# A change to a kernel

A Trainium2 kernel in raw Bass. Each change is traced through the code before it is run; then its result is given, and at the end why.

## The inputs

The reference program's inputs, by name, type and shape:

~~~text
x: float32 [6250, 96]
src: int32 [200000]
dst: int32 [200000]
edge_attr_96: float32 [200000, 96]
L0_gnn_W_edge: float32 [96, 96]
L0_gnn_b_edge: float32 [96]
L0_gnn_eps: float32 []
L0_gnn_W1: float32 [96, 96]
L0_gnn_b1: float32 [96]
L0_gnn_W2: float32 [96, 96]
L0_gnn_b2: float32 [96]
L1_gnn_W: float32 [96, 96]
L1_gnn_b: float32 [96]
~~~

## The kernel

This version passes the check below. Parts that the changes do not touch are left out, as marked.

~~~python
from contextlib import ExitStack
import math
import numpy as np
import concourse.bass as bass
from concourse import mybir
F32 = mybir.dt.float32
F16 = mybir.dt.float16
I16 = mybir.dt.int16
I32 = mybir.dt.int32
ALU = mybir.AluOpType
ACT = mybir.ActivationFunctionType
AX = mybir.AxisListType
P = 128
N = 6250
E = 200000
D = 96
NP = 125
NJ = N // NP
LN_EPS = 1e-5
MSG_EPS = 1e-7
T = 8
CE = T * P
T_END = -(-E // P) % T
NS = 4
RS = 8
IS = 16
NC = -(-E // (CE * NS)) * NS
HC = NC // 2
WIN = 128
WIN_LOG2 = 7
WN = 8
WC = WN * NJ
NB = -(-N // P)
BW = P // WN
BU = 6
FEAT = 5760
DB = 36
GB = NB - DB
FETCH = [20, 20, 20, 19, 19, 19, 19, 19, 18, 18, 18, 18, 15]
FETCH_AT = [sum(FETCH[:g]) for g in range(GB + 1)]
LEAD = 6
ORDER = []
for d in range(DB):
    ORDER.append(d)
    ORDER.extend(DB + g for g in range(GB) if LEAD + 5 * g // 2 == d + 1)
assert len(ORDER) == NB
EPAD = P * max(FETCH)
NE = 4
HIGH_ON_ACT = (2, 4)
NW2 = 2
NWIN = NB * BW
NPAD = NB * P - 1
NW = NPAD + 1 + WIN
MAXWIN = NW // WIN + 1
NT = NC * T
QT = -(-NT // P)
SC = 12
NSTEP = NC * SC
assert NSTEP > NT + NWIN - 1
GS = 3
GC = SC // GS
CB = 4
PW = 2
NPAIR = NWIN // PW
PB = CB // PW
OB = 4
SB = 392
assert NPAIR == SB and NPAIR % OB == 0
KEPT = DB * BW // PW
assert KEPT % OB == 0
MW = 20
assert MW >= SC + GC + 2
MS = 5
LO_SCALE = 2048.0
P_SCALE = 0.25
COUNT_MAX = 2048.0
JG = 5
NG = NJ // JG
UC = 250
UP = UC // NJ
HB = 4
TH = T // 2
NU = 5
UN = NJ // NU
AU = 7
EVEN = NP // 16 * 16
def gnn_kernel(nc, x, src, dst, tile_src, tile_dst, edge_t, edge_ends, w_edge_t, b_edge, eps,
               w1_t, b1, w2_t, b2, wg, bg, out):
    table0 = nc.dram_tensor("table0", (N, D), F32, kind="Internal").ap()
    table1 = nc.dram_tensor("table1", (N, 2 * D), F32, kind="Internal").ap()
    residual = nc.dram_tensor("residual", (N, D), F32, kind="Internal").ap()
    counts = nc.dram_tensor("counts", (P, NWIN, WC), F16, kind="Internal").ap()
    with ExitStack() as ctx:
        def sb(name, shape, dt=F32):
            return ctx.enter_context(nc.sbuf_tensor(name, shape, dt))
        def sem(name):
            return ctx.enter_context(nc.semaphore(name))
        xs = sb("xs", [NP, NJ, D])
        features_buf = sb("features_buf", [P, NJ * D])
        hs = features_buf[0:NP, :].rearrange("p (j d) -> p j d", d=D)
        planes = sb("planes", [P, 2 * NW])
        acc = planes[0:D, :].rearrange("f (a n) -> f a n", a=2)
        zone = sb("zone", [P, NS * CE + SC * WC // 2])
        rows_buf = sb("rows_buf", [P, BW * WC])
        onehot = sb("onehot", [P, 2, T, WIN])
        onehot_x = sb("onehot_x", [P, T, WIN])
        index = sb("index", [P, IS, T], I32)
        dstf = sb("dstf", [P, NC * T])
        first_bc = sb("first_bc", [P, NC])
        rel_x = sb("rel_x", [P, T])
        win_step = sb("win_step", [P, MAXWIN])
        iota_w = sb("iota_w", [P, WIN])
        iota_c = sb("iota_c", [P, WC], I16)
        ident = sb("ident", [P, P])
        upper = sb("upper", [P, P])
        ones = sb("ones", [P, P])
        ones16 = sb("ones16", [P, P], F16)
        zeros = sb("zeros", [P, WC])
        iota_i = sb("iota_i", [P, P], I32)
        iota_d = sb("iota_d", [P, P], I32)
        iota_ti = sb("iota_ti", [P, QT], I32)
        iota_t = sb("iota_t", [P, QT])
        step_i = sb("step_i", [P, MAXWIN], I32)
        span = sb("span", [P, 2, NC])
        ends = sb("ends", [HC, 2, 2])
        dspan = sb("dspan", [HC, 2])
        ispan = sb("ispan", [HC, 2], I32)
        more_i = sb("more_i", [HC, 2], I32)
        more = sb("more", [HC, 2])
        diag = sb("diag", [HC, 2, HC])
        meta = sb("meta", [1, NC, MW], I32)
        tail = sb("tail", [1, NC + 1, 3], I32)
        ready = sb("ready", [1, NPAIR], I32)
        tstat = sb("tstat", [P, 3, QT])
        tstat_i = sb("tstat_i", [P, 3, QT], I32)
        tile_win = sb("tile_win", [P, 3, QT])
        disorder = sb("disorder", [P, QT])
# ... lines 138 to 143 left out
        most_over = sb("most_over", [1, 1])
        block_start = sb("block_start", [1, NB], I32)
        fetch_ends = sb("fetch_ends", [P, 2, FETCH_AT[GB]], I32)
        fetch_at = sb("fetch_at", [P, FETCH_AT[GB]])
        reach = sb("reach", [P, QT])
        last_win = sb("last_win", [P, QT])
        row_sum = sb("row_sum", [P, NPAIR])
        fast = sb("fast", [1, 1], I32)
        exp_bias = sb("exp_bias", [P, 1])
        wet = sb("wet", [P, D])
# ... lines 154 to 169 left out
        rows = rows_buf[:, 0:RS * T * D].rearrange("p (s t d) -> p s t d", s=RS, t=T)
# ... lines 171 to 188 left out
        after = flat_hot[:, NSTEP // 2 + SB:NSTEP // 2 + SB + P]
# ... lines 190 to 196 left out
        HJ = NJ // 2
# ... lines 198 to 208 left out
        ps = ctx.enter_context(nc.psum_tensor("ps", [P, 8, 512], F32))
# ... lines 210 to 228 left out
        bias_added = sem("bias_added")
        table_out = sem("table_out")
        span_ready = sem("span_ready")
        span_turned = sem("span_turned")
# ... lines 233 to 244 left out
        mask_used = sem("mask_used")
        tile_ps = sem("tile_ps")
        part_ps = sem("part_ps")
        ready_ps = sem("ready_ps")
        part_out = sem("part_out")
        epsp_ready = sem("epsp_ready")
        turned = sem("turned")
        turned_out = sem("turned_out")
        hidden_ps = sem("hidden_ps")
        hidden_out = sem("hidden_out")
        node_ps = sem("node_ps")
        node_out = sem("node_out")
        fast_ready = sem("fast_ready")
        update_ready = sem("update_ready")
        out_done = sem("out_done")
        vchain = sem("vchain")
        gathers_begun = sem("gathers_begun")
        iota_moved = sem("iota_moved")
        index_in = [sem(f"index_in{h}") for h in range(2)]
        edges_in = [sem(f"edges_in{h}") for h in range(2)]
        rows_in = [sem(f"rows_in{u}") for u in range(RS)]
        x_index = [sem(f"x_index{h}") for h in range(2)]
        x_rows = [sem(f"x_rows{u}") for u in range(NS)]
        ea_done = sem("ea_done")
        add_done = sem("add_done")
        msg_done = sem("msg_done")
        onehot_done = sem("onehot_done")
        sum_done = sem("sum_done")
        acc_done = sem("acc_done")
        layer_summed = sem("layer_summed")
        x_first = [sem(f"x_first{l}") for l in range(2)]
        x_onehot = [sem(f"x_onehot{l}") for l in range(2)]
        x_sum = [sem(f"x_sum{l}") for l in range(2)]
        x_acc = [sem(f"x_acc{l}") for l in range(2)]
        row_done = sem("row_done")
        pair_done = sem("pair_done")
        step_done = sem("step_done")
        moved = sem("moved")
        cleared = sem("cleared")
        first_clear = sem("first_clear")
        stored = [sem(f"stored{u}") for u in range(OB)]
        logit_ready = sem("logit_ready")
        exp_ready = sem("exp_ready")
# ... lines 288 to 316 left out
        final_out = [sem(f"final_out{u}") for u in range(BU)]
        def load(engine, row, lo, n, most):
            regs = [engine.alloc_register(engine_name(engine) + f"_reg{k}") for k in range(n)]
            engine.reg_load(regs, row[0:1, bass.ds(lo, n)])
            values = [engine.snap(r, min_val=0, max_val=m) for r, m in zip(regs, most)]
            for r in regs:
                engine.free_register(r)
            return values
        def at_least_zero(engine, value, most):
            reg = engine.alloc_register(engine_name(engine) + "_low")
            engine.reg_alu(reg, value, 0, ALU.max)
            bounded = engine.snap(reg, min_val=0, max_val=most)
            engine.free_register(reg)
            return bounded
        names = [0]
        def engine_name(engine):
            names[0] += 1
            return f"meta{names[0]}"
        flat_meta = meta[:, :, :].rearrange("a c m -> a (c m)")
        flat_tail = tail[:, :, :].rearrange("a c m -> a (c m)")
        def by_column(buf):
            return buf.rearrange("f (p j) -> f j p", j=NJ)
        def turned_group(dest, g):
            return [(by_column(dest)[:, g * JG + j0:g * JG + j0 + n, :],
                     ps[0:D, 2 * (g % 2) + b, 0:n * P].rearrange("f (j p) -> f j p", p=P)[:, :, 0:NP])
                    for b, j0, n in ((0, 0, 4), (1, 4, 1))]
        def fast_of(engine):
            engine.wait_ge(fast_ready, 1)
            return engine.value_load(fast[0:1, 0:1], min_val=0, max_val=1)
        def tile_groups(b):
            return range(max(0, b * SB - NWIN) // P, min(QT, (b * SB + SB - 1) // P + 1))
        def by_tile(buf, dt):
            return buf.bitcast(dt).rearrange("p (q e) -> p q e", q=QT)
        def fetched_before(g):
            return 16 * sum(FETCH[g % 2:g:2])
        weighted, own_rows = table1.bitcast(F16), table0
        def wait_high(engine, u):
            on_act = u in HIGH_ON_ACT
            engine.wait_ge(exp_high[on_act], sum((v in HIGH_ON_ACT) == on_act for v in range(u + 1)))
# ... lines 356 to 358 left out
        def _(sp):
            def load_index(c, half):
                u = half * (IS // 2)
                sp.dma_start(index[:, u:u + IS // 2, :].rearrange("p s t -> p (s t)"),
                             src[:, bass.ds(c * T, T * IS // 2)]).then_inc(index_in[half], 16)
            def load_edges(c, half):
                u = half * (NS // 2)
                sp.dma_start(edges[0:D, u:u + NS // 2, :].rearrange("f s e -> f (s e)"),
                             edge_t[:, bass.ds(c * CE, CE * NS // 2)]).then_inc(edges_in[half], 16)
            nodes = x.rearrange("(p j) d -> p j d", j=NJ)
            for u in range(NU):
                for part in (slice(0, EVEN), slice(EVEN, NP)):
                    sp.dma_start(xs[part, units[u], :], nodes[part, units[u], :]).then_inc(x_in[u], 16)
            sp.wait_ge(x_in[NU - 2], 32)
            sp.dma_start(dstf[:, :].bitcast(I32), dst).then_inc(dst_in, 16)
            for half in range(2):
                load_index(half * (IS // 2), half)
            sp.dma_start(t_dst.bitcast(I32), tile_dst).then_inc(tile_dst_in, 16)
            sp.dma_start(t_src.bitcast(I32), tile_src).then_inc(tile_src_in, 16)
            for buf, w in ((wet[0:D, :], w_edge_t), (w1s[:, :], w1_t), (w2s[:, :], w2_t), (bias2[:, :], b2.to_broadcast([NP, D])),
                           (wgs[0:D, :], wg), (wgs[D:D + 1, :], bg), (b1c[:, :], b1)):
                sp.dma_start(buf, w).then_inc(w_in, 16)
            sp.dma_start(epsc[:, :], eps.to_broadcast([D, 1])).then_inc(w_in, 16)
            sp.wait_ge(bias_row, 1)
            sp.dma_start(wet[D:D + 1, :], b_edge).then_inc(w_in, 16)
            for half in range(2):
                load_edges(half * NS // 2, half)
            def edges_after(c, half):
                sp.wait_ge(ea_done, c + 2)
                load_edges(c + NS, half)
            def index_after(c, half):
                sp.wait_ge(add_done, c + 2 * RS)
                load_index(c + IS, half)
            with sp.Fori(0, NC // IS - 1) as i:
                for u in range(0, IS, 2):
                    edges_after(i * IS + u, u // 2 % 2)
                    if u % RS == RS - 2:
                        index_after(i * IS + (u + 2 - RS), u // RS)
            for c in range(NC - IS - NS, NC - NS, 2):
                edges_after(c, c // 2 % 2)
                if c == NC - NS - IS + RS - 2:
                    index_after(c + 2 - RS, 0)
            with sp.If(fast_of(sp) > 0):
                def block_load(b):
                    sp.dma_start(blocks[b % 3], counts[:, b * BW:(b + 1) * BW, :].rearrange("p w c -> p (w c)")
                                 ).then_inc(block_in[b % 3], 16)
                def own_store(u):
                    sp.wait_ge(features, NU + u + 1)
                    for part in (slice(0, EVEN), slice(EVEN, NP)):
                        sp.dma_start(own_rows.rearrange("(p j) d -> p j d", j=NJ)[part, units[u], :],
                                     hs[part, units[u], :]).then_inc(own_out, 16)
                def weighted_store(u):
                    wait_high(sp, u)
                    sp.wait_ge(exp_low, u + 1)
                    sp.wait_ge(weighted_high, u + 1)
                    sp.wait_ge(parts_ready, u + 1)
                    for part in (slice(0, EVEN), slice(EVEN, NP)):
                        sp.dma_start(weighted.rearrange("(p j) d -> p j d", j=NJ)[part, units[u], :],
                                     table16[part, units[u], :]).then_inc(weighted_out, 16)
                block_load(0)
                sp.wait_ge(starts_ready, 1)
                for g, start in enumerate(load(sp, block_start, DB, GB, [E] * GB)):
                    n = FETCH[g]
                    sp.dma_start(fetch_ends[:, :, FETCH_AT[g]:FETCH_AT[g] + n],
                                 edge_ends[:, bass.ds(start, P * n)].rearrange("e (p k) -> p e k", k=n)
                                 ).then_inc(fetch_in, 16)
                sp.wait_ge(node_out, NG)
# ... lines 426 to 443 left out
                for b in range(3, DB):
                    sp.wait_ge(block_ps, 2 + ORDER.index(b - 3) + 1)
                    block_load(b)
            with sp.Else():
# ... lines 448 to 455 left out
        def _(pool):
# ... lines 457 to 462 left out
            nc.gpsimd.memset(ones16[:, :], 1.0).then_inc(filled, 1)
            nc.gpsimd.iota(iota_s, pattern=[[1, NSTEP]], base=0, channel_multiplier=0,
                           allow_small_or_imprecise_dtypes=True).then_inc(iota_ready, 1)
            nc.gpsimd.iota(iota_c[:, :], pattern=[[1, WC]], base=0, channel_multiplier=0,
                           allow_small_or_imprecise_dtypes=True).then_inc(iota_ready, 1)
            nc.gpsimd.memset(zeros[:, :], 0.0).then_inc(filled, 1)
            pool.wait_ge(filled, 3)
            pool.wait_ge(iota_ready, 6)
            nc.gpsimd.memset(node_t[D:P, :, :], 1.0).then_inc(filled, 1)
            pool.wait_ge(scaled, NU)
            nc.gpsimd.memset(zone[D:P, 0:NS * CE], 1.0).then_inc(filled, 1)
            def gather(into, table, at, signal, tiles=T):
                for t in range(tiles):
                    nc.gpsimd.indirect_dma_start(
                        out=into[:, t, :], out_offset=None, in_=table,
                        in_offset=bass.IndirectOffsetOnAxis(ap=at[:, t:t + 1], axis=0)).then_inc(signal, 16)
            def chunk_rows(i, u, tiles=T):
                pool.wait_ge(add_done, i * IS + (u + 1))
                if u % RS == 0:
                    pool.wait_ge(index_in[u // RS], (i + 1) * 16)
                pool.sem_inc(gathers_begun, 1)
                gather(rows[:, u % RS], table0, index[:, u], rows_in[u % RS], tiles)
            pool.wait_ge(table_out, 2 * NU * 16)
            with pool.Fori(0, NC // IS) as i:
                for u in range(IS):
                    chunk_rows(i, u)
            for u in range(NC % IS - 1):
                chunk_rows(NC // IS, u)
            chunk_rows(NC // IS, NC % IS - 1, T_END)
            with pool.If(fast_of(pool) < 1):
                pool.wait_ge(step_done, SC + NSTEP)
                nc.gpsimd.memset(zone[D:P, NS * CE:NB * P], 1.0).then_inc(ones_ready, 1)
                pool.wait_ge(stage_out, 32)
                with pool.Fori(0, NC // NS) as i:
                    for u in range(NS):
                        pool.wait_ge(sum_done, i * NS + (u + NC + 2))
                        pool.wait_ge(x_index[u // 2], (i + 1) * 16)
                        pool.sem_inc(gathers_begun, 1)
                        gather(rows_x[:, u], table1, index[:, u], x_rows[u])
            with pool.Else():
                pool.wait_ge(fetch_in, GB * 16)
                pool.wait_ge(own_out, 2 * NU * 16)
                pool.wait_ge(weighted_out, 2 * NU * 16)
                for g in range(GB):
                    if g >= 2:
                        pool.wait_ge(block_ps, 2 + ORDER.index(DB + g - 2) + 1)
                    gather(fetched[g % 2], weighted, fetch_ends[:, 0, FETCH_AT[g]:FETCH_AT[g + 1]], fetched_in[g % 2], FETCH[g])
            pool.end_ifs()
        @block.tensor
        def _(pe):
            pe.sem_inc(sum_done, NS)
            pe.sem_inc(step_done, SC)
            pe.sem_inc(mask_used, MS)
            pe.sem_inc(block_ps, 2)
            def transposes(layer):
                for g in range(NG):
                    pe.wait_ge(features, layer * NU + g * JG // UN + 1)
                    if layer == 0 and (g + 1) * JG % UN == 0:
                        pe.wait_ge(more_features, g * JG // UN + 1)
                    if g >= 2:
                        pe.wait_ge(turned_out, layer * NG + g - 1)
                    for k in range(JG):
                        last = nc.tensor.transpose(
                            ps[0:D, 2 * (g % 2) + k // 4, (k % 4) * P:(k % 4) * P + NP],
                            hs[:, g * JG + k, :], ident[0:NP, 0:NP])
                    last.then_inc(turned, 1)
            def sums(layer, u, into, hot, tiles=range(T)):
                values = (msg[:, u % 2], rows_x[:, u])[layer]
                for part in range(layer + 1):
                    for t in tiles:
                        last = nc.tensor.matmul(into[:, part * WIN:(part + 1) * WIN],
                                                values[:, t, part * D:(part + 1) * D],
                                                hot[:, t, :], start=(t == 0), stop=(t == T - 1))
                return last
            def more_sums(layer, u, more_of, before_of):
                with pe.If(more_of > 0):
                    with pe.Fori(0, more_of) as k:
                        pe.wait_ge(x_onehot[layer], before_of + k + 1)
                        sums(layer, u, sum_ps[u % 2], onehot_x[:, :, :]).then_inc(x_sum[layer], 1)
            def edge_linear(u, half):
                for t in range(half * TH, (half + 1) * TH):
                    last = nc.tensor.matmul(ea_ps[:, half, (t % TH) * D:(t % TH + 1) * D],
                                            edges[:, u, t * P:(t + 1) * P], wet[:, :], start=True, stop=True)
                return last
            def count_checks(g):
                if g == 0:
                    pe.wait_ge(bad_ready, 3)
                    nc.tensor.transpose(ps[0:1, 6, 0:P], bad[:, 2:3], ident[:, :])
                    nc.tensor.matmul(ps[0:1, 6, P:P + NB], ones[:, 0:1], in_block[:, :], start=True, stop=True)
                    nc.tensor.matmul(ps[0:NB, 7, 0:1], in_block[:, :], ones[:, 0:1], start=True, stop=True).then_inc(bad_ps, 1)
                if g == 3:
                    pe.wait_ge(edges_moved, 1)
                    nc.tensor.matmul(ps[0:1, 5, 0:NB], block_edges[:, :], upper[0:NB, 0:NB], start=True, stop=True
                                     ).then_inc(starts_ps, 1)
            def node_layer(ready, n_ready, inputs, weight, layer):
                pe.wait_ge(ready, n_ready)
                for g in range(NG):
                    if g >= 4:
                        pe.wait_ge(node_out, layer * NG + g - 3)
                    for k in range(JG):
                        last = nc.tensor.matmul(ps[0:NP, g % 4, k * D:(k + 1) * D],
                                                inputs[:, g * JG + k, :], weight[:, :],
                                                start=True, stop=True)
                    last.then_inc(node_ps, 1)
                    if layer == 0:
                        count_checks(g)
# ... lines 569 to 643 left out
            def count_steps(c, u, g, banks, free):
                pe.wait_ge(pair_done, c * GC + (g + 1))
                pe.wait_ge(cleared, free)
                for k in range(GS):
                    nc.tensor.matmul(count_ps[:, bass.ds(banks[k], WC)], row_hot[:, u % 2, g * GS + k, :],
                                     pair_hot[:, g * GS + k, :], start=False, stop=False,
                                     skip_group_check=True).then_inc(step_done, 1)
            def steps_of(c):
                values = load(pe, flat_meta, c * MW, SC + GC + 2,
                              [(CB - 1) * 512] * SC + [NPAIR] * GC + [MAXWIN, NC * MAXWIN])
                free = [at_least_zero(pe, values[SC + g], NPAIR) for g in range(GC)]
                more_of, before_of = values[SC + GC:]
                return ([(values[g * GS:(g + 1) * GS], free[g]) for g in range(GC)],
                        [more_of, at_least_zero(pe, before_of, NC * MAXWIN)])
            def chunk(i, u, ends=False):
# ... lines 659 to 663 left out
                pe.wait_ge(msg_done, c + 1)
                pe.wait_ge(edges_in[v // 2], (i + (1 if v else 2)) * 16)
                edge_linear(v, 0)
                count_steps(c, u, 1, *steps[1])
# ... lines 668 to 671 left out
                count_steps(c, u, 2, *steps[2])
                sums(0, u, sum_ps[u % 2], onehot[:, u % 2], range(TH, T)).then_inc(sum_done, 1)
                if ends:
                    more_sums(0, u, *more_at)
# ... lines 676 to 679 left out
            def last_sums(c, u):
                pe.wait_ge(msg_done, c + 1)
                pe.wait_ge(onehot_done, c + 1)
                pe.wait_ge(acc_done, c + 1)
                for t in range(T_END):
                    last = nc.tensor.matmul(sum_ps[u % 2][:, 0:WIN], msg[:, u % 2, t, :], onehot[:, u % 2, t, :],
                                            start=(t == 0), stop=(t == T_END - 1))
                last.then_inc(sum_done, 1)
                more_of, before_of = load(pe, flat_tail, (c + 1) * 3, 2, [MAXWIN, NC * MAXWIN])
                more_sums(0, u, more_of, at_least_zero(pe, before_of, NC * MAXWIN))
# ... lines 690 to 707 left out
                def block_sums(s, b):
                    pe.wait_ge(block_in[b % 3], (b // 3 + 1) * 16)
                    pe.wait_ge(soft_done, s + 1)
                    for j in range(NJ):
                        last = nc.tensor.matmul(
                            ps[:, s % 2, 0:4 * D], blocks[b % 3][0:NP].rearrange("p (d j) -> p j d", j=NJ)[:, j, :],
                            table16[0:NP, j, :], start=(j == 0), stop=(j == NJ - 1))
                    last.then_inc(block_ps, 1)
                def fetched_sums(s, g):
                    pe.wait_ge(fetched_in[g % 2], fetched_before(g + 2))
                    pe.wait_ge(fetch_hot_done, g + 1)
                    pe.wait_ge(soft_done, s + 1)
                    for k in range(FETCH[g]):
                        last = nc.tensor.matmul(ps[:, s % 2, 0:4 * D], fetch_hot[g % 2][:, k, :],
                                                fetched[g % 2][:, k, :], start=(k == 0), stop=(k == FETCH[g] - 1))
                    last.then_inc(block_ps, 1)
                def turn(b, u):
                    pe.wait_ge(soft_done, b + 3)
                    pe.wait_ge(soft_added, b + 1)
                    nc.tensor.transpose(ps[0:D, 2 + u % 2, 0:P], soft[:, u % 2, 3, 0:D], ident[:, :]
                                        ).then_inc(soft_turned, 1)
                def finish(b, u):
                    pe.wait_ge(soft_added, b + 3)
                    pe.wait_ge(final_ready, b + 1)
                    nc.tensor.matmul(ps[:, 4 + u % 2, 0:D], node_t[0:D + 1, u % 2, :], wgs[:, :],
                                     start=True, stop=True).then_inc(final_ps, 1)
# ... lines 734 to 775 left out
        def _(act):
# ... lines 777 to 779 left out
            def deviation_of(layer, u):
                act.wait_ge(variance, layer * NU + u + 1)
                nc.scalar.activation(deviations[:, units[u]], mean_var[:, units[u], 1], ACT.Sqrt,
                                     bias=ln_eps[0:NP, 0:1]).then_inc(deviation, 1)
            def feature(layer, u):
                act.wait_ge(scaled, layer * NU + u + 1)
                for j in range(u * UN, u * UN + (AU, UN)[layer]):
                    last = nc.scalar.activation(hs[:, j, :], xs[:, j, :], ACT.Relu, scale=inverse[:, j:j + 1],
                                                bias=shift[:, j:j + 1])
                last.then_inc(features, 1)
            def norm(layer, store):
                deviation_of(layer, 0)
                for u in range(1, NU):
                    deviation_of(layer, u)
                    feature(layer, u - 1)
                    store(u - 1)
                feature(layer, NU - 1)
                store(NU - 1)
            def table_store(u):
                act.wait_ge(features, u + 1)
                act.wait_ge(more_features, u + 1)
                for part in (slice(0, EVEN), slice(EVEN, NP)):
                    act.dma_start(table0.rearrange("(p j) d -> p j d", j=NJ)[part, units[u], :],
                                  hs[part, units[u], :]).then_inc(table_out, 16)
            def load_index(c, half):
                u = half * (NS // 2)
                act.dma_start(index[:, u:u + NS // 2, :].rearrange("p s t -> p (s t)"),
                              src[:, bass.ds(c * T, T * NS // 2)]).then_inc(x_index[half], 16)
            act.wait_ge(eps_ready, 1)
            nc.scalar.activation(ln_eps[:, 1:2], ln_eps[:, 0:1], ACT.Sqrt)
# ... lines 810 to 819 left out
            for what, bank, lo in ((0, 7, NC), (1, 5, 0), (2, 7, 0)):
                nc.scalar.activation(tail[:, 1:NC + 1, what], ps[0:1, bank, lo:lo + NC], ACT.Copy).then_inc(tail_out, 1)
                if what < 2:
                    nc.scalar.activation(meta[:, :, SC + GC + what], ps[0:1, bank, lo:lo + NC], ACT.Copy
# ... lines 824 to 832 left out
            def close(p, k, needed, kept):
                bank = count_ps.rearrange("p (b c) -> p b c", b=CB)[:, PW * (k % PB):PW * (k % PB + 1), 0:WC]
                act.wait_ge(step_done, at_least_zero(act, needed, SC + NSTEP))
                if kept:
                    act.wait_ge(stored[k], p * (16 // OB) + (16 - k * (16 // OB)))
                nc.scalar.activation(count_out[:, k], bank, ACT.Copy,
                                     accum_out=row_sum[:, bass.ds(p, 1)]).then_inc(moved, 1)
                act.wait_ge(moved, p + 1)
                nc.scalar.activation(bank, zeros[:, :].rearrange("p (w c) -> p w c", w=1).to_broadcast([P, PW, WC]),
                                     ACT.Copy).then_inc(cleared, 1)
                if kept:
                    act.dma_start(counts[:, bass.ds(p * PW, PW), :], count_out[:, k]).then_inc(stored[k], 16)
            act.wait_ge(table_out, 2 * NU * 16)
            act.wait_ge(filled, 5)
            act.wait_ge(first_clear, 1)
# ... lines 848 to 866 left out
                def exp_of(u):
                    act.wait_ge(features, NU + u + 1)
                    if u >= NE:
                        act.wait_ge(weighted_ready, u - NE + 1)
                        wait_high(act, u - NE)
                        act.wait_ge(exp_low, u - NE + 1)
                    nc.scalar.activation(exps[:, u % NE], hs[:, units[u], :], ACT.Exp, bias=exp_bias[0:NP, 0:1]
                                         ).then_inc(fexp_ready, 1)
                def exp_high_of(u):
                    act.wait_ge(fexp_ready, u + 1)
                    nc.scalar.activation(table16[0:NP, units[u], 2 * D:3 * D], exps[:, u % NE], ACT.Copy,
                                         scale=1.0 / LO_SCALE).then_inc(exp_high[1], 1)
                def product_high(u):
                    act.wait_ge(weighted_ready, u + 1)
                    nc.scalar.activation(table16[0:NP, units[u], 0:D], products[:, u % NW2], ACT.Copy,
                                         scale=1.0 / LO_SCALE).then_inc(weighted_high, 1)
# ... lines 883 to 897 left out
                def rows_of(s):
                    b = ORDER[s]
                    n = min(P, N - b * P)
                    return n, slice(b * P, b * P + n)
                def residual_load(s):
                    n, rows_at = rows_of(s)
                    if s >= 2:
                        act.dma_start(own[0:n, s % BU, :], own_rows[rows_at, :]).then_inc(residual_in[s % BU], 16)
                    act.dma_start(final[0:n, s % BU, :], residual[rows_at, :]).then_inc(residual_in[s % BU], 16)
# ... lines 907 to 936 left out
        def _(dve):
            def chained(signal):
                steps = [0]
                def chain(ins):
                    steps[0] += 1
                    ins.then_inc(signal, 1)
                    dve.wait_ge(signal, steps[0])
                return chain
            chain = chained(vchain)
            def moments_of(layer, u):
                for j in range(u * UN, (u + 1) * UN):
                    last = nc.vector.bn_stats(out=moments[:, j, :], in_=xs[:, j, :])
                chain(last)
                for j in range(u * UN, (u + 1) * UN):
                    last = nc.vector.bn_aggr(out=mean_var[:, j, :], in_=moments[:, j, :])
                last.then_inc(variance, 1)
            def scale_of(layer, u):
                dve.wait_ge(deviation, layer * NU + u + 1)
                chain(nc.vector.reciprocal(inverse[:, units[u]], deviations[:, units[u]]))
                nc.vector.scalar_tensor_tensor(shift[:, units[u]], mean_var[:, units[u], 0], -1.0,
                                               inverse[:, units[u]], ALU.mult, ALU.mult).then_inc(scaled, 1)
            def features_of(u):
                dve.wait_ge(scaled, u + 1)
                for j in range(u * UN + AU, (u + 1) * UN):
                    last = nc.vector.tensor_scalar(hs[:, j, :], xs[:, j, :], inverse[:, j:j + 1], shift[:, j:j + 1],
                                                   ALU.mult, ALU.add)
                chain(last)
                rest = hs[:, u * UN + AU:(u + 1) * UN, :]
                nc.vector.tensor_scalar(rest, rest, 0.0, None, ALU.max).then_inc(more_features, 1)
            def hot(into, n, columns, numbers=iota_w[:, :]):
                return nc.vector.tensor_tensor(
                    into, numbers.rearrange("p (a j) -> p a j", a=1).to_broadcast([P, n, P]),
                    columns.rearrange("p (k a) -> p k a", a=1).to_broadcast([P, n, P]), ALU.is_equal)
            def add_window(layer, sums_of, first):
                window = acc[:, 0:layer + 1, bass.ds(first, WIN)]
                return nc.vector.tensor_tensor(
                    window, window, sums_of[:, 0:(layer + 1) * WIN].rearrange("f (a w) -> f a w", w=WIN), ALU.add)
            def take_sums(layer, u, c, values):
# ... lines 975 to 979 left out
                with dve.If(n > 0):
                    with dve.Fori(0, n) as k:
                        nc.vector.tensor_scalar(rel_x[:, :], dstf[:, bass.ds(c * T, T)],
                                                win_step[:, bass.ds(k, 1)], None,
                                                ALU.subtract).then_inc(x_first[layer], 1)
                        dve.wait_ge(x_first[layer], before + k + 1)
                        dve.wait_ge(acc_done, c + (3 + layer * NC))
                        hot(onehot_x[:, :, :], T, rel_x[:, :]).then_inc(x_onehot[layer], 1)
                        dve.wait_ge(x_sum[layer], before + k + 1)
                        at = nc.s_assert_within(
                            first + (k + 1) * WIN, 0, NPAD,
                            skip_runtime_bounds_check_because="it is at most the chunk's last node")
                        add_window(layer, sum_ps[u % 2], at).then_inc(x_acc[layer], 1)
                        dve.wait_ge(x_acc[layer], before + k + 1)
            def add_node(layer, g):
                dve.wait_ge(node_ps, layer * NG + g + 1)
                part = xs[:, g * JG:(g + 1) * JG, :].rearrange("p j d -> p (j d)")
                nc.vector.tensor_tensor(part, part, ps[0:NP, g % 4, 0:JG * D], ALU.add).then_inc(node_out, 1)
            dve.sem_inc(acc_done, 2)
            dve.sem_inc(add_done, RS)
# ... lines 1000 to 1033 left out
            dve.wait_ge(tile_dst_in, 16)
            nc.vector.tensor_reduce(tstat[:, 1, :], by_tile(t_dst, I32), AX.X, ALU.max).then_inc(most_ready, 1)
            nc.vector.tensor_reduce(tstat[:, 0, :], by_tile(t_dst, I32), AX.X, ALU.min)
            dve.wait_ge(span_turned, 1)
# ... lines 1038 to 1051 left out
            chain(nc.vector.tensor_scalar(row, row, 1.5 * 2 ** 23, None, ALU.add))
            nc.vector.tensor_scalar(row, row, -1.5 * 2 ** 23, None, ALU.add).then_inc(part_ready, 1)
            dve.wait_ge(part_ready, 1)
            chain(nc.vector.tensor_tensor(pair, by_tile(t_dst, I32), row, ALU.subtract))
# ... lines 1056 to 1068 left out
            chain(nc.vector.tensor_tensor(disorder[:, :], tile_win[:, 0, :], tile_win[:, 2, :], ALU.is_lt))
            nc.vector.tensor_reduce(bad[:, 0:1], disorder[:, :], AX.X, ALU.add).then_inc(bad_ready, 1)
            dve.wait_ge(meta_ps, 1)
            chain(nc.vector.tensor_copy(first_bc[:, :], ps[:, 4, 0:NC]))
# ... lines 1073 to 1103 left out
            def tile_masks(b, done):
                for q in tile_groups(b):
                    done += 1
                    dve.wait_ge(mask_used, done)
                    nc.vector.tensor_scalar(masks[:, (done - 1) % MS, :], step_tile[:, b * SB:(b + 1) * SB],
                                            iota_t[:, q:q + 1], None, ALU.is_equal).then_inc(mask_ready, 1)
                return done
            done = tile_masks(0, done)
            for b in range(NSTEP // SB):
# ... lines 1113 to 1118 left out
                chain(nc.vector.scalar_tensor_tensor(step_pair[:, these], neg_win, float(WC), ps[:, bank + 1, 0:SB],
                                                     ALU.mult, ALU.add))
                nc.vector.scalar_tensor_tensor(step_pair[:, these], ps[:, bank, 0:SB], 512.0, step_pair[:, these],
                                               ALU.mult, ALU.add).then_inc(part_out, 1)
            step_win = step_tile[0:1, :].bitcast(I32)
            chain(nc.vector.tensor_tensor(step_win, iota_s[0:1, :], step_tile[0:1, :], ALU.subtract))
            pair_no = meta[:, :, SC:SC + GC]
            chain(nc.vector.tensor_scalar(pair_no, step_win.rearrange("a (c g s) -> a c g s", g=GC, s=GS)[:, :, :, GS - 1],
                                          PW.bit_length() - 1, None, ALU.logical_shift_right))
            nc.vector.tensor_scalar(pair_no, pair_no, 1, None, ALU.add)
            nc.vector.tensor_scalar(meta[:, :, 0:SC], step_win.rearrange("a (c s) -> a c s", s=SC), CB - 1, 9,
                                    ALU.bitwise_and, ALU.logical_shift_left).then_inc(meta_ready, 1)
            dve.wait_ge(turned_out, NG)
            dve.wait_ge(row_out, NSTEP // SB)
            for k in range(2):
                nc.vector.tensor_copy(iota_ps[k], iota_w[:, :]).then_inc(iota_moved, 1)
            dve.wait_ge(iota_moved, 2)
            dve.wait_ge(meta_ready, 1)
            dve.wait_ge(tail_out, 5)
            by_bank = ea_ps.rearrange("p a (b d) -> p a b d", d=D)
            def add_rows(i, u):
                dve.wait_ge(ea_done, i * IS + (u + 1))
                into = rows[:, u % RS].rearrange("p (a b) d -> p a b d", b=TH)
                rounds = i * (IS // RS) + (1 + u // RS)
                dve.wait_ge(rows_in[u % RS], rounds * (16 * T))
                nc.vector.tensor_tensor(by_bank, by_bank, into, ALU.add).then_inc(add_done, 1)
            def last_rows(c):
                ea = by_bank[:, 0, 0:T_END, :]
                dve.wait_ge(ea_done, c + 1)
                dve.wait_ge(rows_in[c % RS], (c // RS) * (16 * T) + 16 * T_END)
                nc.vector.tensor_tensor(ea, ea, rows[:, c % RS, 0:T_END, :], ALU.add).then_inc(add_done, 1)
                dve.wait_ge(add_done, c + RS + 1)
                nc.vector.tensor_scalar(msg[:, c % 2, 0:T_END, :], ea, 0.0, None, ALU.max).then_inc(msg_done, 1)
            def take_max(i, u):
                dve.wait_ge(add_done, i * IS + (u + RS + 1))
                dve.wait_ge(sum_done, i * IS + (u + 3))
                nc.vector.tensor_scalar(msg[:, u % 2].rearrange("p (a b) d -> p a b d", b=TH), by_bank,
                                        0.0, None, ALU.max).then_inc(msg_done, 1)
            def edge_hots(i, u):
                dve.wait_ge(sum_done, i * IS + (u + 3))
                hot(onehot[:, u % 2], T, dstf[:, bass.ds(i * (IS * T) + u * T, T)], iota_ps[u % 2]
                    ).then_inc(onehot_done, 1)
            def row_hots(i, u):
                hot(row_hot[:, u % 2], SC, step_row[:, bass.ds(i * (IS * SC) + u * SC, SC)], iota_ps[u % 2]
                    ).then_inc(row_done, 1)
            def pair_hots(i, u, g):
                dve.wait_ge(step_done, i * (IS * SC) + (u * SC + (g + 1) * GS))
                for k in range(g * GS, (g + 1) * GS):
                    last = nc.vector.tensor_scalar(pair_hot[:, k, :], iota_c[:, :],
                                                   step_pair[:, bass.ds(i * (IS * SC) + (u * SC + k), 1)], None,
                                                   ALU.is_equal)
                last.then_inc(pair_done, 1)
            limits = [MAXWIN, NC * MAXWIN, NPAD]
            def period(i, u, last_values):
                pair_hots(i, u, 0)
                edge_hots(i, u + 1)
                pair_hots(i, u, 1)
                dve.wait_ge(step_done, i * (IS * SC) + (u + 1) * SC)
                row_hots(i, u + 1)
                pair_hots(i, u, 2)
                if last_values:
                    take_sums(0, u - 1, i * IS + (u - 1), last_values)
                pair_hots(i, u, 3)
            def next_rows(i, u):
                add_rows(i, u + 1)
                take_max(i, u + 1)
# ... lines 1185 to 1221 left out
            for k in range(N // UC):
# ... lines 1223 to 1225 left out
                nc.vector.tensor_scalar(uT.rearrange("f (j p) -> f p j", j=NJ)[:, k * UP:(k + 1) * UP, :],
                                        ps[0:D, k % HB, 0:UC].rearrange("f (p j) -> f p j", j=NJ), b1c[:, 0:1],
                                        0.0, ALU.add, ALU.max).then_inc(hidden_out, 1)
            dve.wait_ge(bias_added, NU)
            dve.wait_ge(cleared, PB + NPAIR)
# ... lines 1231 to 1254 left out
            with dve.If(flag > 0):
                def weigh(u):
                    dve.wait_ge(fexp_ready, u + 1)
                    if u >= NW2:
                        dve.wait_ge(weighted_high, u - NW2 + 1)
                        dve.wait_ge(parts_ready, u - NW2 + 1)
                    nc.vector.scalar_tensor_tensor(products[:, u % NW2], hs[:, units[u], :], P_SCALE, exps[:, u % NE],
                                                   ALU.mult, ALU.mult).then_inc(weighted_ready, 1)
                def exp_high_of(u):
                    dve.wait_ge(fexp_ready, u + 1)
                    nc.vector.tensor_scalar(table16[0:NP, units[u], 2 * D:3 * D], exps[:, u % NE], 1.0 / LO_SCALE, None,
                                            ALU.mult).then_inc(exp_high[0], 1)
                def exp_rest(u):
                    wait_high(dve, u)
                    nc.vector.scalar_tensor_tensor(table16[0:NP, units[u], 3 * D:4 * D],
                                                   table16[0:NP, units[u], 2 * D:3 * D], -LO_SCALE, exps[:, u % NE],
                                                   ALU.mult, ALU.add).then_inc(exp_low, 1)
                def product_rest(u):
                    dve.wait_ge(weighted_ready, u + 1)
                    dve.wait_ge(weighted_high, u + 1)
                    nc.vector.scalar_tensor_tensor(table16[0:NP, units[u], D:2 * D], table16[0:NP, units[u], 0:D],
                                                   -LO_SCALE, products[:, u % NW2],
                                                   ALU.mult, ALU.add).then_inc(parts_ready, 1)
                weigh(0)
                exp_high_of(0)
# ... lines 1280 to 1295 left out
                def fetch_places():
                    dve.wait_ge(fetch_in, GB * 16)
                    for g in range(GB):
                        at = slice(FETCH_AT[g], FETCH_AT[g + 1])
                        nc.vector.tensor_scalar(fetch_at[:, at], fetch_ends[:, 1, at], float((DB + g) * P), None,
                                                ALU.subtract).then_inc(fetch_at_ready, 1)
                def fetch_hots(g):
                    dve.wait_ge(fetch_at_ready, g + 1)
                    if g >= 2:
                        dve.wait_ge(block_ps, 2 + ORDER.index(DB + g - 2) + 1)
                    for k in range(FETCH[g]):
                        last = nc.vector.tensor_scalar(fetch_hot[g % 2][:, k, :], iota_c[:, 0:P],
                                                       fetch_at[:, FETCH_AT[g] + k:FETCH_AT[g] + k + 1], None,
                                                       ALU.is_equal)
                    last.then_inc(fetch_hot_done, 1)
                def softmax(b, u, i):
# ... lines 1312 to 1318 left out
                    nc.vector.scalar_tensor_tensor(
                        soft[:, slot, 0, :].rearrange("p (q d) -> p q d", q=2), found[:, :, 1, :], 1.0 / LO_SCALE,
                        soft[:, slot, 1, :].rearrange("p (q d) -> p q d", q=2), ALU.mult,
                        ALU.add).then_inc(soft_step[1], 1)
                    dve.wait_ge(soft_step[1], b + 1)
                    nc.vector.tensor_scalar(soft[:, slot, 2, 0:D], weight, 0.5, None, ALU.max
# ... lines 1325 to 1338 left out
                def add_aggregate(b, slot):
                    dve.wait_ge(soft_turned, b + 1)
                    nc.vector.tensor_copy(node_t[0:D, slot, :], ps[0:D, 2 + slot, 0:P]).then_inc(soft_added, 1)
                def add_final(b, u, i, n=P):
                    dve.wait_ge(final_ps, b + 1)
                    to = final[0:n, u % BU, :]
                    nc.vector.tensor_tensor(to, to, ps[0:n, 4 + u % 2, 0:D], ALU.add).then_inc(final_ready, 1)
                fetch_places()
                softmax(0, 0, 0)
# ... lines 1348 to 1359 left out
            with dve.Else():
# ... lines 1361 to 1366 left out
                for half in range(2):
                    if half:
                        dve.wait_ge(stage_out, 16)
                    nc.vector.tensor_scalar(stage[:, :, 0:D], hs[:, half * HJ:(half + 1) * HJ, :], MSG_EPS, None,
                                            ALU.add).then_inc(logit_ready, 1)
                    dve.wait_ge(exp_ready, half + 1)
                    nc.vector.tensor_tensor(stage[:, :, 0:D], stage[:, :, 0:D], stage[:, :, D:2 * D],
                                            ALU.mult).then_inc(stage_ready, 1)
                chain(nc.vector.memset(acc[:, :, :], 0.0))
                with dve.Fori(0, NC // NS) as i:
                    for u in range(NS):
                        c = i * NS + u
                        values = load(dve, flat_tail, c * 3 + 3, 3, limits)
                        dve.wait_ge(sum_done, c + (3 + NC))
                        hot(onehot[:, u % 2], T, dstf[:, bass.ds(c * T, T)]).then_inc(onehot_done, 1)
                        if u:
                            take_sums(1, u - 1, c - 1, last_values)
# ... lines 1384 to 1390 left out
                dve.wait_ge(turned_out, 2 * NG)
                nc.vector.tensor_tensor(h1t[0:D, 0:N], h1t[0:D, 0:N], total, ALU.add).then_inc(update_ready, 1)
                for g in range(NG):
                    add_node(1, g)
            dve.end_ifs()
_ORDER = ("x", "src", "dst", "tile_src", "tile_dst", "edge_t", "edge_ends", "w_edge_t", "b_edge", "eps",
          "w1_t", "b1", "w2_t", "b2", "wg", "bg")
def kernel(x, src, dst, edge_attr_96, L0_gnn_W_edge, L0_gnn_b_edge, L0_gnn_eps, L0_gnn_W1, L0_gnn_b1,
           L0_gnn_W2, L0_gnn_b2, L1_gnn_W, L1_gnn_b):
    import concourse.bacc as bacc
    from concourse.bass_utils import run_bass_kernel_spmd
    def tiles(a, n, pad):
        full = np.full((n * P,), pad, np.int32)
        full[:E] = np.asarray(a)
        return full.reshape(n, P)
    def by_tile(t):
        return np.ascontiguousarray(t.reshape(QT, P, P).transpose(1, 0, 2).reshape(P, QT * P))
# ... lines 1408 to 1419 left out
        "tile_src": by_tile(tiles(src, QT * P, 0)),
# ... lines 1421 to 1434 left out
    args = [nc.dram_tensor(k, arrays[k].shape, mybir.dt.from_np(arrays[k].dtype), kind="ExternalInput").ap()
            for k in _ORDER]
    out = nc.dram_tensor("out", (N, D), F32, kind="ExternalOutput").ap()
# ... lines 1438 to 1441 left out
~~~

## The check

Each version is built for the chip and then run in the instruction-level simulator with its race detector on. The run must end, and the outputs must be finite and agree with the reference within bounds. A version can fail by a data race, a semaphore race, a deadlock, NaN or inf, wrong values, a read of memory that it has not written, or a refusal by the build. The simulator fills memory that was never written with NaN and refuses most reads of bytes that still belong to an earlier tile.

## Change 1, to the kernel above

~~~diff
--- before.py
+++ after.py
@@ -24,6 +24,10 @@
 NS = 4
 RS = 8
 IS = 16
+SU = 4
+ST = T - 1
+SR = 32
+SL = 16
 NC = -(-E // (CE * NS)) * NS
 HC = NC // 2
 WIN = 128
@@ -108,6 +112,8 @@
         dstf = sb("dstf", [P, NC * T])
         first_bc = sb("first_bc", [P, NC])
         rel_x = sb("rel_x", [P, T])
+        single = sb("single", [P, D])
+        single_at = sb("single_at", [1, P], I32)
         win_step = sb("win_step", [P, MAXWIN])
         iota_w = sb("iota_w", [P, WIN])
         iota_c = sb("iota_c", [P, WC], I16)
@@ -263,6 +269,9 @@
         index_in = [sem(f"index_in{h}") for h in range(2)]
         edges_in = [sem(f"edges_in{h}") for h in range(2)]
         rows_in = [sem(f"rows_in{u}") for u in range(RS)]
+        single_at_in = sem("single_at_in")
+        single_in = sem("single_in")
+        singles_begun = sem("singles_begun")
         x_index = [sem(f"x_index{h}") for h in range(2)]
         x_rows = [sem(f"x_rows{u}") for u in range(NS)]
         ea_done = sem("ea_done")
@@ -389,15 +398,38 @@
             def index_after(c, half):
                 sp.wait_ge(add_done, c + 2 * RS)
                 load_index(c + IS, half)
+            def load_single(at):
+                sp.dma_start(single_at[:, :], tile_src[(ST + SU * T) % P:][0:1, bass.ds(at, P)]).then_inc(single_at_in, 16)
+            def single_rows(lo):
+                for r in range(lo, lo + SR, SL):
+                    for e, row in enumerate(load(sp, single_at, r, SL, [N - 1] * SL)):
+                        sp.dma_start(single[r + e:r + e + 1, :], table0[bass.ds(row, 1), :]).then_inc(single_in, 16)
+            load_single(0)
+            sp.wait_ge(table_out, 2 * NU * 16)
+            sp.wait_ge(single_at_in, 16)
+            for lo in range(0, P, SR):
+                single_rows(lo)
+            load_single(P)
+            def single_step(i, u):
+                if u == RS:
+                    sp.wait_ge(add_done, i * IS + (SU + 1 + RS))
+                    sp.wait_ge(single_at_in, (i + 2) * 16)
+                    sp.sem_inc(singles_begun, 1)
+                if u >= RS:
+                    single_rows((u - RS) // 2 * SR)
+                if u == IS - 2:
+                    load_single(i * P + 2 * P)
             with sp.Fori(0, NC // IS - 1) as i:
                 for u in range(0, IS, 2):
                     edges_after(i * IS + u, u // 2 % 2)
                     if u % RS == RS - 2:
                         index_after(i * IS + (u + 2 - RS), u // RS)
+                    single_step(i, u)
             for c in range(NC - IS - NS, NC - NS, 2):
                 edges_after(c, c // 2 % 2)
                 if c == NC - NS - IS + RS - 2:
                     index_after(c + 2 - RS, 0)
+            sp.wait_ge(single_at_in, (NC // IS + 1) * 16)
             with sp.If(fast_of(sp) > 0):
                 def block_load(b):
                     sp.dma_start(blocks[b % 3], counts[:, b * BW:(b + 1) * BW, :].rearrange("p w c -> p (w c)")
@@ -481,7 +513,7 @@
                 if u % RS == 0:
                     pool.wait_ge(index_in[u // RS], (i + 1) * 16)
                 pool.sem_inc(gathers_begun, 1)
-                gather(rows[:, u % RS], table0, index[:, u], rows_in[u % RS], tiles)
+                gather(rows[:, u % RS], table0, index[:, u], rows_in[u % RS], ST if u == SU else tiles)
             pool.wait_ge(table_out, 2 * NU * 16)
             with pool.Fori(0, NC // IS) as i:
                 for u in range(IS):
@@ -1140,8 +1172,18 @@
                 dve.wait_ge(ea_done, i * IS + (u + 1))
                 into = rows[:, u % RS].rearrange("p (a b) d -> p a b d", b=TH)
                 rounds = i * (IS // RS) + (1 + u // RS)
-                dve.wait_ge(rows_in[u % RS], rounds * (16 * T))
-                nc.vector.tensor_tensor(by_bank, by_bank, into, ALU.add).then_inc(add_done, 1)
+                short = i * (2 * 16 * T - 16) + ((1 + u // RS) * 16 * T - (u // IS + (u % IS >= SU)) * 16)
+                if u % IS != SU:
+                    dve.wait_ge(rows_in[u % RS], short if u % RS == SU else rounds * (16 * T))
+                    nc.vector.tensor_tensor(by_bank, by_bank, into, ALU.add).then_inc(add_done, 1)
+                else:
+                    dve.wait_ge(rows_in[SU], short)
+                    nc.vector.tensor_tensor(by_bank[:, 0], by_bank[:, 0], into[:, 0], ALU.add)
+                    nc.vector.tensor_tensor(by_bank[:, 1, 0:TH - 1], by_bank[:, 1, 0:TH - 1], into[:, 1, 0:TH - 1],
+                                            ALU.add)
+                    dve.wait_ge(single_in, (i + (u // IS + 1)) * (16 * P))
+                    nc.vector.tensor_tensor(by_bank[:, 1, TH - 1], by_bank[:, 1, TH - 1], single[:, :], ALU.add
+                                            ).then_inc(add_done, 1)
             def last_rows(c):
                 ea = by_bank[:, 0, 0:T_END, :]
                 dve.wait_ge(ea_done, c + 1)
~~~

### Trace

1. The diff, hunk by hunk.
   - Constants SU=4, ST=7, SR=32, SL=16.
   - SBUF tensors `single` [128,96] fp32 and `single_at` [1,128] int32.
   - Semaphores `single_at_in`, `single_in`, `singles_begun`.
   - SP: `load_single`, `single_rows`, a prologue that waits on `table_out`, `single_step` in the Fori, and a wait after the last edge loads.
   - Pool: `chunk_rows` gathers 7 tiles when `u == SU`.
   - DVE: `add_rows` gets new wait counts for slot 4 and a three-part add.

2. Constants. NC = ceil(200000/4096)*4 = 196, so NC//IS = 12 and NC%IS = 4. T_END = 1563 % 8 = 3 and QT = 13. Chunks with u = 4 are 4, 20, ..., 180, twelve in all. The tail calls use u = 0..2 and then u = 3, so no tail chunk is short. The expression `ST if u == SU else tiles` leaves T_END alone.

3. Do the indices name the missing tile? Chunk 16i+4, tile 7 is global tile (16i+4)*8+7 = 128i+39. `by_tile` puts tile q*128+p at row p, columns q*128 onward. The row is (7+32)%128 = 39 and the column is 128i, which is what `load_single` uses. Loads are at 0, at 128, then at i*128+256 for i = 0..10. The last covers 1536..1663 of 1664 columns, in bounds. `tiles(src, QT * P, 0)` is int32, as is `single_at`. Each row e of `single` receives `table0[row]` for edge e, which is partition e of the gathered tile. The mapping closes.

4. Who writes `single_at` before each read? Before the prologue's reads stands `sp.wait_ge(single_at_in, 16)` with only one load issued. The second load is issued after all 128 values were read into registers, and the row DMAs use those registers. In the loop at u = 8 the wait is (i+2)*16: for i=0 that is 32 after two loads, for i=5 it is 112 after seven, for i=10 it is 192 after twelve. The overwrite at u = 14 comes after `single_rows(96)`. At the end thirteen loads make 208 = (12+1)*16, the final wait. No two of these loads are in flight together, so no partial counts mix.

5. Does `single_step` cover all rows? u = 8, 10, 12, 14 give lo = 0, 32, 64, 96, each in two loads of 16 registers. That is 128 DMAs per trip. The prologue fills batch 0, and trips 0..10 fill batches 1..11, so twelve batches serve twelve chunks. Chunk 180 uses batch 11, issued in trip 10. Every partition of `single` is written before it is read.

6. Can `single_in` pass early? One batch adds 128*16 = 2048. For chunk 16i+4 DVE waits for (i+1)*2048: 2048, 12288 for i=5, 24576 for i=11. The Trainium skill's page on DMA warns that DMAs in flight on one semaphore let a partial count pass, and says only the full count means that the data has landed. Here each wait takes the full count of everything issued, provided that batch i+1 is not issued earlier. SP first waits for `add_done >= 16i+13`. `add_done` begins at 8 and chunk c brings it to 9+c, so 16i+13 is exactly chunk 16i+4. That increment sits on the add that reads `single` and follows the wait. This closes both the mixed count and the overwrite of `single`.

7. Slot 4 of `rows`. Each trip adds 7*16 = 112 for u=4 and 128 for u=12, 240 in all. `short` gives: i=0, u=4: 128-16 = 112; u=12: 256-16 = 240; i=5, u=4: 1200+112 = 1312; i=11, u=12: 2640+240 = 2880. All equal the increments issued. The gather for u=12 waits for `add_done >= 16i+13`, so it cannot add to the count during the wait for 112. Slots other than 4 keep `rounds`; u = 16 from `next_rows(i, 15)` is slot 0. `last_rows` uses slot 3, with (195//8)*128+48 = 3120, matching 24 full rounds and three tiles.

8. Shapes and memory of the adds. `by_bank[:, 0]` and `into[:, 0]` are [128,4,96]; the second pair is [128,3,96]; the last is [128,96] in both PSUM and `single`. The parts are disjoint and cover all eight tiles. Each instruction has one PSUM input and fp32 output, so the one-PSUM-input rule holds. Tile 7 of the short slot is not read.

9. Only the third add increments `add_done`; do `take_max` and the next gather see the first two finished? The Trainium skill's page on VectorE says that a next op starts only when the pipe has emptied, with a warning that this does not make a same-engine read-after-write safe without a semaphore. The reader `take_max` waits for `add_done`, incremented by an instruction later in the strict FIFO. Its trailing part reads the third add's own output, covered by that increment. The earlier two adds precede it with a wait in between. The suspicion closes.

10. PSUM against TensorE: is a bank touched while DVE adds in parts? DVE begins after `ea_done`. The next `edge_linear` in `chunk` comes after `pe.wait_ge(msg_done, c + 1)`, and `msg_done` follows `add_done`. Part of `chunk` is left out, but the printed half shows this guard.

11. Can SP's new waits deadlock? The prologue waits for `table_out` 160, produced by ACT stores from features, which need only loads that SP issued earlier. The first four edge chunks are queued before it. In the loop at u=6, `index_after` already waits for 16i+16, so 16i+13 at u=8 is met. At u=14 `index_after(16i+8)` waits for chunk 16i+15's add. Those edges were issued earlier, up to 16i+17 at u=12, and chunk 16i+4's batch was issued in the previous trip. The last 32 rows of the next batch then go out before chunk 16i+20 needs them. No cycle appears.

12. `table0` is later rewritten as `own_rows`. Reads by the row DMAs end before the DVE wait at chunk 180. `own_store` waits for `features` of layer 1, which follows DVE's later `scaled`. That orders the write after the reads. The reads come after all table stores by the 160 wait.

13. Legality and resources. `load` takes 16 registers, while PE already takes 18 and SP already takes 13 with dynamic DMA offsets. Row bounds N-1 with length 1 stay inside `table0`. `singles_begun` has no waiter in the printed lines. Growth is 384+512 bytes per partition; the total cannot be formed because several allocations are left out. The Trainium skill does not say the largest value of a semaphore; 24576 is the highest here.

14. No printed line yields a fault. The riskiest access is the rewrite of `single` while DVE may still read it, closed by `sp.wait_ge(add_done, i * IS + (SU + 1 + RS))`. Remaining doubt lies in the unprinted space total and register handling. The forecast is that it passes.

Verdict before the run: it passes the check (chance of passing: 84 in 100).

### Result

The version passed the check. It also gave the right result on a Trainium2 chip.

## Why change 1 passed

A near version was refused by the build:

~~~text
negative_wait: it waits on a semaphore against a negative constant, or a register that may be negative, for which a chip waits for ever: leave such a wait out: ['DVE_tmp_11738', 'DVE_tmp_13186']
loaded_wait: it waits on a semaphore against a value that is loaded from memory and that nothing bounds; a chip waits for ever on a negative one: load it with value_load(min_val=, max_val=), which asserts them, or wait against max(value, 0): ['DVE_tmp_11738', 'DVE_tmp_13186']
~~~

From that version to this one:

~~~diff
--- before.py
+++ after.py
@@ -272,4 +272,5 @@
         single_at_in = sem("single_at_in")
         single_in = sem("single_in")
+        singles_begun = sem("singles_begun")
         x_index = [sem(f"x_index{h}") for h in range(2)]
         x_rows = [sem(f"x_rows{u}") for u in range(NS)]
@@ -414,4 +415,5 @@
                     sp.wait_ge(add_done, i * IS + (SU + 1 + RS))
                     sp.wait_ge(single_at_in, (i + 2) * 16)
+                    sp.sem_inc(singles_begun, 1)
                 if u >= RS:
                     single_rows((u - RS) // 2 * SR)
@@ -1171,10 +1173,10 @@
                 into = rows[:, u % RS].rearrange("p (a b) d -> p a b d", b=TH)
                 rounds = i * (IS // RS) + (1 + u // RS)
+                short = i * (2 * 16 * T - 16) + ((1 + u // RS) * 16 * T - (u // IS + (u % IS >= SU)) * 16)
                 if u % IS != SU:
-                    before = (i + (u // IS + (u % IS > SU))) * 16 if u % RS == SU else 0
-                    dve.wait_ge(rows_in[u % RS], rounds * (16 * T) - before)
+                    dve.wait_ge(rows_in[u % RS], short if u % RS == SU else rounds * (16 * T))
                     nc.vector.tensor_tensor(by_bank, by_bank, into, ALU.add).then_inc(add_done, 1)
                 else:
-                    dve.wait_ge(rows_in[SU], rounds * (16 * T) - (i + (u // IS + 1)) * 16)
+                    dve.wait_ge(rows_in[SU], short)
                     nc.vector.tensor_tensor(by_bank[:, 0], by_bank[:, 0], into[:, 0], ALU.add)
                     nc.vector.tensor_tensor(by_bank[:, 1, 0:TH - 1], by_bank[:, 1, 0:TH - 1], into[:, 1, 0:TH - 1],
~~~

The added waits run inside loops over a register `i`, and the builder must know that each target cannot be negative. The rule comes from the message: no wait against "a register that may be negative". The near version subtracted two expressions in `i`: `rounds * (16 * T) - before` and `rounds * (16 * T) - (i + (u // IS + 1)) * 16`. Its message lists two DVE temporaries, and its second line says of the same two that nothing bounds the value. The message does not name the waits, but the only DVE waits in a loop whose target the repair rewrites are those on slot 4 of `rows_in`, for u = 12 and u = 20. The diff also adds `singles_begun`, on which no printed line waits, so it changes no wait target.

The values were sound: 240i + 240 for u = 12, and 128(2i+3) - 16(i+2) = 240i + 352 for u = 20. What was missing is a bound the builder could see. `short` gives the same numbers as `i * (2 * 16 * T - 16)` plus a positive constant, with no subtraction of a register.

The counts must also be right: trip `i` adds 7 tiles then 8 to slot 4, so 112 + 128 = 240. The buffer is safe because `sp.wait_ge(add_done, i * IS + (SU + 1 + RS))` equals 16i+13, which chunk 16i+4's add reaches last, after reading `single`. The refusal does not test this ordering; the passing run and the chip result agree with it.

The trace in hindsight. Steps 6 and 7 decided it: the full `single_in` counts, the release at 16i+13, and slot 4's 112 and 240 all recount correctly. The trace never asked whether the builder can bound a wait target built from `i`, which is what refused the near version; step 14 only left "register handling" as a doubt.

Step 9 says "a next op starts only when the pipe has emptied"; the same skill page adds that a next op that is not held starts earlier. The wait that step 9 puts between the adds is on `single_in`, which the first two adds do not increment, so it does not show that they have finished; the run and the chip showed no fault there. Steps 10 and 12 rested partly on left-out lines of `chunk` and the second layer. The result settles the space total, the register count and the semaphore's 24576 for this kernel.

To carry over. When a change makes a semaphore target depend on a loop register, check that it is written as a nonnegative multiple plus a nonnegative constant; a difference of register terms may be refused even where its values are positive.
